# A change to a kernel

A Trainium2 kernel in Tile for eight cores. Each change is traced through the code before it is run; then its result is given, and at the end why.

## The inputs

From the reference program:

~~~python
kernel_name = 'mk_adj_preln_d1_adj_r2_899ddf'
_drawn_inputs = setup_float32
def setup_float32(seed: int=0):
    np.random.seed(seed)
    _w = jnp.asarray
    def _rec_inputs():
        import jax
        import jax.numpy as jnp
        _gk = jax.random.key(0)
        x = 7.22e-05 + 1 * jax.random.normal(jax.random.fold_in(_gk, 1), (4096, 512), jnp.float32)
        _a = jax.random.bernoulli(jax.random.fold_in(_gk, 2), 0.000976562, (4096, 4096))
        _af = _a.astype(jnp.float32)
        adj = _af
        return (x, adj)
    x, adj = _rec_inputs()
    def _L0_gnn_setup():
        import jax, jax.numpy as jnp
        import numpy as np
        N = 4096
        D = 512
        key = jax.random.key(0)
        ks = jax.random.split(key, 13)
        w_scale = 1.0 / np.sqrt(D)
        inp = {'query': jax.random.normal(ks[0], (N, D), dtype=jnp.float32), 'key': jax.random.normal(ks[1], (N, D), dtype=jnp.float32), 'value': jax.random.normal(ks[2], (N, D), dtype=jnp.float32), 'adj_matrix': jax.random.randint(ks[3], (N, N), 0, 2).astype(jnp.float32), 'Wq': jax.random.normal(ks[4], (D, D), dtype=jnp.float32) * w_scale, 'bq': jax.random.normal(ks[5], (D,), dtype=jnp.float32) * 0.01, 'Wk': jax.random.normal(ks[6], (D, D), dtype=jnp.float32) * w_scale, 'bk': jax.random.normal(ks[7], (D,), dtype=jnp.float32) * 0.01, 'Wv': jax.random.normal(ks[8], (D, D), dtype=jnp.float32) * w_scale, 'bv': jax.random.normal(ks[9], (D,), dtype=jnp.float32) * 0.01, 'Wm': jax.random.normal(ks[10], (D, D), dtype=jnp.float32) * w_scale, 'bm': jax.random.normal(ks[11], (D,), dtype=jnp.float32) * 0.01}
        return inp
    _L0_gnn_all = _L0_gnn_setup()
    _L0_gnn_in = {k: v for k, v in _L0_gnn_all.items() if k in ('key', 'value', 'Wq', 'bq', 'Wk', 'bk', 'Wv', 'bv', 'Wm', 'bm')}
    del _L0_gnn_all
    return {'x': x, 'adj': adj, 'L0_gnn_key': _L0_gnn_in['key'], 'L0_gnn_value': _L0_gnn_in['value'], 'L0_gnn_Wq': _L0_gnn_in['Wq'], 'L0_gnn_bq': _L0_gnn_in['bq'], 'L0_gnn_Wk': _L0_gnn_in['Wk'], 'L0_gnn_bk': _L0_gnn_in['bk'], 'L0_gnn_Wv': _L0_gnn_in['Wv'], 'L0_gnn_bv': _L0_gnn_in['bv'], 'L0_gnn_Wm': _L0_gnn_in['Wm'], 'L0_gnn_bm': _L0_gnn_in['bm']}
def setup_float32(seed=0):
    import zlib
    import numpy as np
    out = dict(_drawn_inputs(seed))
    spreads = {}
    factors = {'L0_gnn_bq': 45.838, 'L0_gnn_bk': 64.0, 'L0_gnn_bv': 6.794, 'L0_gnn_bm': 6.348}
    for name, (base, spread) in spreads.items():
        noise = np.random.default_rng([zlib.crc32(name.encode()), seed]).standard_normal(out[name].shape)
        drawn = base * np.exp(spread * noise) if base else spread * noise
        out[name] = jnp.asarray(drawn.astype(out[name].dtype))
    for name, factor in factors.items():
        out[name] = (out[name] * factor).astype(out[name].dtype)
    return out
def setup_inputs():
    return {k: jnp.asarray(v).astype(jnp.bfloat16) for k, v in setup_float32(0).items()}
~~~

## The kernel

This version passes the check below.

~~~python
import contextlib
import ml_dtypes
import numpy as np
import concourse.bass as bass
from concourse import mybir
CORES = ("core_a", "core_b", "hbm")
def input_shard_spec():
    return {
        "x": (CORES, None),
        "adj": (CORES, None),
        "L0_gnn_Wk": (None, CORES),
        "L0_gnn_Wv": (None, ("core_a", "core_b")),
        "L0_gnn_Wm": ("hbm", None),
    }
def kernel(tc, ins, outs):
    nc = tc.nc
    bf = mybir.dt.bfloat16
    f32 = mybir.dt.float32
    ALU = mybir.AluOpType
    ACT = mybir.ActivationFunctionType
    ENG = mybir.EngineType
    P = 128
    N, D = 4096, 512
    NB = 4
    DC = D // P
    W = 1024
    NJ = N // W
    MC = N // P
    H = 256
    E = D // 8
    GROUPS = [list(range(8))]
    DOWN, UP = 1e-9, 1e9
    QS = DOWN / 64.0
    TINY = 1e-5 * DOWN
    u16 = mybir.dt.uint16
    out = outs[0]
    x, adj = ins["x"], ins["adj"]
    key, value = ins["L0_gnn_key"], ins["L0_gnn_value"]
    Wq, bq = ins["L0_gnn_Wq"], ins["L0_gnn_bq"]
    Wk, bk = ins["L0_gnn_Wk"], ins["L0_gnn_bk"]
    Wv, bv = ins["L0_gnn_Wv"], ins["L0_gnn_bv"]
    Wm, bm = ins["L0_gnn_Wm"], ins["L0_gnn_bm"]
    eye = nc.inline_tensor(np.eye(P, dtype=ml_dtypes.bfloat16), name="eye")
    ALL = {ENG.PE, ENG.SP, ENG.Pool, ENG.DVE, ENG.Activation}
    with contextlib.ExitStack() as st:
        const = st.enter_context(tc.sbuf_pool(name="const", bufs=1))
        work = st.enter_context(tc.sbuf_pool(name="work", bufs=2))
        zpool = st.enter_context(tc.sbuf_pool(name="zpool", bufs=3))
        ps_s = st.enter_context(tc.psum_pool(name="ps_s", bufs=1))
        ps_u = st.enter_context(tc.psum_pool(name="ps_u", bufs=2))
        ps_m = st.enter_context(tc.psum_pool(name="ps_m", bufs=2))
        st.enter_context(tc.manual_schedule(engines=ALL))
        def ctile(shape, dt, name, tag=None):
            return const.tile(shape, dt, name=name, tag=tag or name)
        turn = [0]
        def two_banks(shape):
            turn[0] ^= 1
            return ps_s.tile(shape, f32, name=f"ps{turn[0]}")
        x_sb = ctile([P, NB, D], bf, "x_sb")
        xr = x[:, :].rearrange("(b p) d -> p b d", p=P)
        Wq_sb = ctile([P, DC, D], bf, "Wq_sb")
        Wk_sb = ctile([P, DC, E], bf, "Wk_sb")
        Wqr = Wq[:, :].rearrange("(c p) d -> p c d", p=P)
        bcol = [ctile([P, DC], bf, f"bcol{i}") for i in range(3)]
        bm_bc = ctile([P, D], bf, "bm_bc")
        ident = ctile([P, P], bf, "ident")
        partA = ctile([P, DC, E], bf, "partA")
        A = ctile([P, DC, 8, E], bf, "A")
        partb = ctile([P, 1], bf, "partb")
        colb = ctile([P, 8, 1], bf, "colb")
        warm = ctile([P, 512], bf, "warm")
        eps = ctile([P, 1], f32, "eps")
        def load_bias(i, t, eng=nc.gpsimd):
            with nc.allow_non_contiguous_dma(reason="bias columns"):
                eng.dma_start(out=bcol[i][:], in_=t[:].rearrange("(c p) -> p c", p=P))
        nc.sync.dma_start(out=x_sb[:, 0:2, :], in_=xr[:, 0:2, :])
        nc.scalar.dma_start(out=Wk_sb[:], in_=Wk[:, :].rearrange("(c p) d -> p c d", p=P))
        nc.sync.dma_start(out=Wq_sb[:, 0:2, :], in_=Wqr[:, 0:2, :])
        nc.sync.dma_start(out=Wq_sb[:, 2:4, :], in_=Wqr[:, 2:4, :])
        load_bias(0, bq, nc.sync)
        nc.sync.dma_start(out=x_sb[:, 2:4, :], in_=xr[:, 2:4, :])
        keyT = [ctile([P, DC, W], bf, f"keyT{j}") for j in range(NJ)]
        adj_sb = [ctile([P, N], bf, f"adj{b}") for b in range(NB)]
        def load_key(i):
            nc.sync.dma_start_transpose(out=keyT[i // 2][:, :, (i % 2) * 512:(i % 2 + 1) * 512],
                                        in_=key[i * 512:(i + 1) * 512, :])
        def load_adj(b, j, eng=nc.sync):
            js = slice(j * W, (j + 1) * W)
            eng.dma_start(out=adj_sb[b][:, js], in_=adj[b * P:(b + 1) * P, js])
        val = [ctile([P, 8, D], bf, f"val{j}") for j in range(4)]
        WmT = ctile([P, DC, H], bf, "WmT")
        Wv_sb = ctile([P, DC, P], bf, "Wv_sb")
        def load_val(j, eng=nc.sync):
            eng.dma_start(out=val[j][:], in_=value[j * W:(j + 1) * W, :].rearrange("(c p) d -> p c d", p=P))
        nc.vector.memset(warm[:], 0.0)
        nc.vector.memset(eps[:], 1e-5)
        def heat(n):
            for i in range(n):
                pw = ps_u.tile([P, 512], f32, name="pu")
                nc.tensor.matmul(pw[:], warm[:, 0:P], warm[:], start=True, stop=True)
        stats = ctile([P, NB, 6], f32, "stats")
        mv = ctile([P, NB, 2], f32, "mv")
        rstd = ctile([P, NB], f32, "rstd")
        nmr = ctile([P, NB], f32, "nmr")
        hT = ctile([P, DC, D], bf, "hT")
        def norm_stats(bs):
            n = slice(bs[0], bs[-1] + 1)
            for b in bs:
                nc.vector.bn_stats(out=stats[:, b, :], in_=x_sb[:, b, :])
            for b in bs:
                nc.vector.bn_aggr(out=mv[:, b, :], in_=stats[:, b, :])
            nc.scalar.activation(rstd[:, n], mv[:, n, 1], ACT.Sqrt, bias=eps[:])
        def norm_apply(bs):
            n = slice(bs[0], bs[-1] + 1)
            nc.vector.reciprocal(rstd[:, n], rstd[:, n])
            nc.vector.scalar_tensor_tensor(out=nmr[:, n], in0=mv[:, n, 0], scalar=-1.0, in1=rstd[:, n],
                                           op0=ALU.mult, op1=ALU.mult)
            hs = []
            for b in bs:
                h = work.tile([P, D], bf, name="h", bufs=4)
                nc.vector.tensor_scalar(h[:], x_sb[:, b, :], rstd[:, b:b + 1], nmr[:, b:b + 1], op0=ALU.mult, op1=ALU.add)
                hs.append(h)
            return hs
        def flip(b, h, dve):
            pt = ps_m.tile([P, D], bf, name="pt")
            for c in range(DC):
                nc.tensor.transpose(pt[:, c * P:(c + 1) * P], h[:, c * P:(c + 1) * P], ident[:])
            to, at = hT[:, :, b * P:(b + 1) * P], pt[:].rearrange("p (c n) -> p c n", c=DC)
            if dve:
                nc.vector.tensor_scalar(to, at, 0.0, None, op0=ALU.max)
            else:
                nc.scalar.activation(to, at, ACT.Relu)
        with tc.collective(replica_groups=GROUPS, shared_outs=[A[:], colb[:]], sems=2) as cc:
            nc.gpsimd.dma_start(out=ident[:], in_=eye[:, :])
            load_bias(1, bk)
            heat(8)
            norm_stats([0, 1])
            h01 = norm_apply([0, 1])
            pa = [two_banks([P, 2, D]) for _ in range(2)]
            for half in range(2):
                for d in range(DC):
                    for c in (2 * half, 2 * half + 1):
                        nc.tensor.matmul(pa[d // 2][:, d % 2, 0:E], Wq_sb[:, c, d * P:(d + 1) * P], Wk_sb[:, c, :],
                                         start=c == 0, stop=c == DC - 1)
                    if half == 1 and d % 2 == 1:
                        nc.scalar.copy(partA[:, d - 1:d + 1, :], pa[d // 2][:, :, 0:E])
            inc = cc.remote_dma_broadcast_einops(A[:], partA[:], remote_sem=cc.sems[0], repeat="R p c e -> S p c R e")
            pc = ps_m.tile([P, 12], f32, name="pt")
            for k in range(2):
                for c in range(DC):
                    nc.tensor.matmul(pc[k * E:(k + 1) * E, 0:1], Wk_sb[:, c, :], bcol[0][:, c:c + 1],
                                     start=c == 0, stop=c == DC - 1)
            nc.scalar.copy(partb[:], pc[:, 0:1])
            incb = cc.remote_dma_broadcast_einops(colb[:], partb[:], remote_sem=cc.sems[1], repeat="R p f -> S p R f")
            cc.wait_inc(cc.sems[0], inc, acquire=[A[:]])
            cc.wait_inc(cc.sems[1], incb, acquire=[colb[:]])
        load_adj(0, 0, nc.scalar)
        load_adj(1, 0, nc.scalar)
        bq_bc = ctile([P, DC, P], bf, "bq_bc")
        nc.gpsimd.tensor_copy(bq_bc[:], bcol[0][:, :].unsqueeze(2).to_broadcast([P, DC, P]))
        flip(0, h01[0], True)
        flip(1, h01[1], False)
        heat(2)
        norm_stats([2, 3])
        pc = ps_u.tile([P, 8], f32, name="pu")
        for d in range(DC):
            for c in range(DC):
                nc.tensor.matmul(pc[:, d:d + 1], Wq_sb[:, c, d * P:(d + 1) * P], bcol[1][:, c:c + 1], start=c == 0, stop=c == DC - 1)
        for c in range(DC):
            nc.tensor.matmul(pc[:, 4:5], bq_bc[:, c, :], bcol[1][:, c:c + 1], start=c == 0, stop=c == DC - 1)
        heat(3)
        wcol = ctile([P, DC], bf, "wcol")
        nc.vector.tensor_copy(wcol[:], pc[:, 0:4])
        bqk = ctile([P, DC + 1], f32, "bqk")
        nc.vector.tensor_scalar(bqk[:, DC:], pc[:, 4:5], QS, None, op0=ALU.mult)
        h23 = norm_apply([2, 3])
        for k in range(2):
            ks = slice(k * E, (k + 1) * E)
            nc.vector.tensor_scalar(bqk[ks, 0:DC], colb[ks, k::2, 0], QS, None, op0=ALU.mult)
        for j in range(NJ):
            load_key(2 * j)
            if j:
                load_adj(0, j)
            load_key(2 * j + 1)
            if j:
                load_adj(1, j)
            if j == 2:
                load_adj(2, 0)
        load_adj(2, 1)
        nc.sync.dma_start_transpose(out=WmT[:], in_=Wm[:, :])
        nc.sync.dma_start(out=Wv_sb[:], in_=Wv[:, :].rearrange("(c p) d -> p c d", p=P))
        nc.sync.dma_start(out=adj_sb[2][:, 2 * W:], in_=adj[2 * P:3 * P, 2 * W:])
        load_val(0)
        qkT = ctile([P, DC, D], bf, "qkT")
        cst = ctile([P, NB], f32, "cst")
        def query(h2):
            ns = slice(h2 * 2 * P, (h2 + 1) * 2 * P)
            pb = ps_m.tile([P, 2], f32, name="pt")
            for b in (0, 1):
                for c in range(DC):
                    nc.tensor.matmul(pb[:, b:b + 1], hT[:, c, ns.start + b * P:ns.start + (b + 1) * P], wcol[:, c:c + 1],
                                     start=c == 0, stop=c == DC - 1)
            nc.scalar.activation(cst[:, 2 * h2:2 * h2 + 2], pb[:], ACT.Identity, bias=bqk[:, DC:], scale=QS)
            pq = [(ps_m if d % 2 else ps_u).tile([P, 2 * P], f32, name="pt" if d % 2 else "pu") for d in range(DC)]
            for d in range(DC):
                for c in range(DC):
                    nc.tensor.matmul(pq[d][:], A[:, c, 2 * d:2 * d + 2, :].rearrange("p r e -> p (r e)"), hT[:, c, ns], start=c == 0, stop=c == DC - 1)
                if d % 2 == 0:
                    nc.vector.tensor_scalar(qkT[:, d, ns], pq[d][:], QS, bqk[:, d:d + 1], op0=ALU.mult, op1=ALU.add)
                else:
                    nc.scalar.activation(qkT[:, d, ns], pq[d][:], ACT.Identity, bias=bqk[:, d:d + 1], scale=QS)
        zb = [None] * NB
        mx = ctile([P, NB, NJ], f32, "mx")
        nm = ctile([P, NB], bf, "nm")
        sm = ctile([P, NB, NJ], f32, "sm")
        rinv = ctile([P, NB], f32, "rinv")
        def bank_half(ps, b, j, half):
            hs = slice(half * 512, (half + 1) * 512)
            for c in range(DC):
                nc.tensor.matmul(ps[:, hs], qkT[:, c, b * P:(b + 1) * P], keyT[j][:, c, hs],
                                 start=c == 0, stop=c == DC - 1)
        def scores(b, j, how=None):
            ps = two_banks([P, W])
            bank_half(ps, b, j, 0)
            bank_half(ps, b, j, 1)
            masks(b, j, ps, how)
        def masks(b, j, ps, how=None):
            if j == 0:
                zb[b] = zpool.tile([P, N], bf, name="zb") if b < 3 else ctile([P, N], bf, "z3", "keyT0")
            js = slice(j * W, (j + 1) * W)
            s = work.tile([P, W], bf, name="s", bufs=5)
            if how == "dve":
                nc.vector.scalar_tensor_tensor(out=s[:], in0=ps[:], scalar=cst[:, b:b + 1], in1=adj_sb[b][:, js],
                                               op0=ALU.add, op1=ALU.mult)
            else:
                nc.scalar.activation(s[:], ps[:], ACT.Identity, bias=cst[:, b:b + 1])
                eng = nc.gpsimd if how == "pool" else nc.vector
                eng.tensor_tensor(out=s[:], in0=s[:], in1=adj_sb[b][:, js], op=ALU.mult)
            pending.append((b, j, s))
            advance()
        pending = []
        halves = []
        def advance(lag=1):
            new = None
            if len(pending) > lag:
                b, j, t = pending.pop(0)
                m = work.tile([P, W], bf, name="m", bufs=3)
                nc.vector.tensor_scalar(m[:].bitcast(u16), t[:].bitcast(u16), 0x7FFF, None, op0=ALU.bitwise_and)
                new = (b, j, t, m)
            if halves:
                masked()
            if new:
                nc.vector.tensor_scalar(new[3][:], new[3][:], TINY, None, op0=ALU.is_lt)
                halves.append(new)
        def masked():
            b, j, t, m = halves.pop(0)
            js = slice(j * W, (j + 1) * W)
            nc.vector.tensor_tensor_reduce(out=zb[b][:, js], in0=t[:], in1=m[:], scale=UP,
                                           scalar=-3e38 if j == 0 else mx[:, b, j - 1:j],
                                           op0=ALU.subtract, op1=ALU.max, accum_out=mx[:, b, j:j + 1])
            if j == NJ - 1:
                nc.vector.tensor_scalar(nm[:, b:b + 1], mx[:, b, NJ - 1:NJ], -1.0, None, op0=ALU.mult)
        probs_T = [ctile([P, MC, P], bf, f"PT{i}") for i in range(NB)]
        def expo(b, j):
            js = slice(j * W, (j + 1) * W)
            nc.scalar.activation(zb[b][:, js], zb[b][:, js], ACT.Exp, bias=nm[:, b:b + 1], accum_out=sm[:, b, j:j + 1])
            nc.sync.dma_start_transpose(out=probs_T[b][:, j * 8:(j + 1) * 8, :], in_=zb[b][:, js])
        def norm_sum(b):
            nc.vector.reduce_sum(rinv[:, b:b + 1], sm[:, b, :], axis=mybir.AxisListType.X)
            nc.vector.reciprocal(rinv[:, b:b + 1], rinv[:, b:b + 1])
        query(0)
        flip(2, h23[0], True)
        flip(3, h23[1], False)
        query(1)
        spare = ctile([P, 1], f32, "spare")
        nc.scalar.activation(spare[:], eps[:], ACT.Exp)
        pair = [two_banks([P, W]) for _ in range(2)]
        for half in range(2):
            for b in range(2):
                bank_half(pair[b], b, 0, half)
        masks(0, 0, pair[0])
        masks(1, 0, pair[1], "pool")
        load_bias(2, bv)
        nc.gpsimd.dma_start(out=bm_bc[:], in_=bm[:].partition_broadcast(P))
        scores(0, 1, "pool")
        scores(1, 1, "pool")
        scores(0, 2, "pool")
        scores(1, 2, "pool")
        scores(2, 0, "pool")
        scores(2, 1, "pool")
        scores(0, 3)
        advance(0)
        scores(1, 3, "pool")
        advance(0)
        advance(0)
        share = ctile([P, H + 2], bf, "share")
        shares = ctile([P, 8, H + 2], bf, "shares", "adj0")
        pb = ps_m.tile([P, H], f32, name="pt")
        for c in range(DC):
            nc.tensor.matmul(pb[:], Wv_sb[:, c, :], WmT[:, c, :], start=c == 0, stop=c == DC - 1)
        nc.scalar.copy(share[:, 0:H], pb[:])
        pb = ps_m.tile([P, 2], f32, name="pt")
        for k in range(2):
            for c in range(DC):
                nc.tensor.matmul(pb[:, k:k + 1], WmT[:, c, k * P:(k + 1) * P], bcol[2][:, c:c + 1], start=c == 0, stop=c == DC - 1)
        nc.scalar.copy(share[:, H:], pb[:])
        with tc.collective(replica_groups=GROUPS, shared_outs=[shares[:]], sems=1) as cc:
            inc = cc.remote_dma_broadcast_einops(shares[:], share[:], remote_sem=cc.sems[0], repeat="R p f -> S p R f")
            cc.wait_inc(cc.sems[0], inc, acquire=[shares[:]])
        nc.gpsimd.dma_start(out=adj_sb[3][:], in_=adj[3 * P:4 * P, :])
        scores(2, 2, "pool")
        expo(0, 0)
        expo(0, 1)
        scores(2, 3, "dve")
        expo(0, 2)
        expo(0, 3)
        scores(3, 0, "pool")
        load_val(1)
        load_val(2)
        load_val(3)
        expo(1, 0)
        scores(3, 1, "dve")
        expo(1, 1)
        expo(1, 2)
        scores(3, 2, "pool")
        expo(1, 3)
        scores(3, 3, "dve")
        expo(2, 0)
        advance(0)
        advance(0)
        expo(2, 1)
        expo(2, 2)
        expo(2, 3)
        for j in range(NJ):
            expo(3, j)
        every = [ctile([P, 8, D], bf, f"every{b}", f"adj{b + 1}") for b in range(3)]
        last = ctile([P, 8, D], bf, "last", "keyT1")
        outr = out[:, :].rearrange("(r b p) f -> b p r f", r=8, p=P)
        outl = out[:, :].rearrange("(r b p) f -> b p r f", r=8, p=64)
        def attend_first(b):
            uT = work.tile([P, DC, P], bf, name="uT128")
            pu = [ps_u.tile([P, P], f32, name="pu") for _ in range(2)] + [ps_m.tile([P, P], f32, name="pt") for _ in range(2)]
            for m in range(MC):
                for i in range(DC):
                    nc.tensor.matmul(pu[i][:], val[m // 8][:, m % 8, i * P:(i + 1) * P], probs_T[b][:, m, :],
                                     start=m == 0, stop=m == MC - 1)
            for i in range(DC):
                nc.vector.tensor_copy(uT[:, i, :], pu[i][:])
            return uT
        def attend(b, n0, n, engines, after=()):
            uT = work.tile([P, DC, n], bf, name=f"uT{n}")
            for i in range(DC):
                pu = ps_u.tile([P, n], f32, name="pu")
                for m in range(MC):
                    nc.tensor.matmul(pu[:], val[m // 8][:, m % 8, i * P:(i + 1) * P], probs_T[b][:, m, n0:n0 + n],
                                     start=m == 0, stop=m == MC - 1)
                if engines[i] == "v":
                    nc.vector.tensor_copy(uT[:, i, :], pu[:])
                else:
                    nc.scalar.copy(uT[:, i, :], pu[:])
                if i < len(after) and after[i]:
                    after[i]()
            return uT
        def rows(b, p0, n, uT, n0):
            po = ps_m.tile([P, 2, H], f32, name="pt")[p0:p0 + n]
            for c in range(DC):
                nc.tensor.matmul(po, uT[:, c, n0:n0 + n], shares[:, 2 * c:2 * c + 2, 0:H], start=c == 0, stop=c == DC - 1)
            mine = work.tile([P, D], bf, name="mine")[p0:p0 + n]
            nc.vector.scalar_tensor_tensor(out=mine, in0=po.rearrange("p a f -> p (a f)"), scalar=rinv[p0:p0 + n, b:b + 1],
                                           in1=xb[p0:p0 + n, b, :], op0=ALU.mult, op1=ALU.add)
            return mine
        xb = ctile([P, NB, D], bf, "xb", "A")
        brow = ctile([P, D], f32, "brow", "Wq_sb")
        col_bc = ctile([P, 2, 2, P], bf, "col_bc", "bq_bc")
        nc.gpsimd.tensor_copy(col_bc[:], shares[:, 0:2, H:].unsqueeze(3).to_broadcast([P, 2, 2, P]))
        uT0 = attend_first(0)
        pb = ps_m.tile([P, D], f32, name="pt")
        for k in range(4):
            nc.tensor.matmul(pb[:, k * P:(k + 1) * P], col_bc[:, k // 2, k % 2, :], ident[:], start=True, stop=True)
        nc.vector.tensor_tensor(out=brow[:], in0=pb[:], in1=bm_bc[:], op=ALU.add)
        for b in range(NB):
            nc.gpsimd.tensor_tensor(out=xb[:, b, :], in0=x_sb[:, b, :], in1=brow[:], op=ALU.add)
        for b in range(NB):
            norm_sum(b)
        m0 = []
        uT1 = attend(1, 0, P, "ssss", (lambda: m0.append(rows(0, 0, P, uT0, 0)),))
        m0 = m0[0]
        with tc.collective(replica_groups=GROUPS, shared_outs=[e[:] for e in every + [last]], sems=5) as cc:
            def send(k, dst, mine):
                inc = cc.remote_dma_broadcast_einops(dst, mine, remote_sem=cc.sems[k], repeat="R p f -> S p R f")
                cc.wait_inc(cc.sems[k], inc, acquire=[dst])
            def out_block(b, m):
                send(b, every[b][:], m)
                nc.sync.dma_start(out=outr[b], in_=every[b][:])
            def out_rows(b, uT):
                out_block(b, rows(b, 0, P, uT, 0))
            def out_half(i, uT):
                m = rows(3, i * 64, 64, uT, 0)
                send(3 + i, last[i * 64:i * 64 + 64], m)
                nc.sync.dma_start(out=outl[6 + i], in_=last[i * 64:i * 64 + 64])
            out_block(0, m0)
            out_rows(1, uT1)
            uT2 = attend(2, 0, P, "ssss")
            uT3 = attend(3, 0, 64, "ssss", (lambda: out_rows(2, uT2),))
            uT4 = attend(3, 64, 64, "ssss", (lambda: out_half(0, uT3),))
            out_half(1, uT4)
~~~

## The check

Each version is built for the chip and then run in the instruction-level simulator with its race detector on. The run must end, and the outputs must be finite and agree with the reference within bounds. A version can fail by a data race, a semaphore race, a deadlock, NaN or inf, wrong values, a read of memory that it has not written, or a refusal by the build. The simulator fills memory that was never written with NaN and refuses most reads of bytes that still belong to an earlier tile. Tile gives a tile its slot at its first write; tiles of one tag take their slots in the order in which the code first writes them, while other ready work may be reordered; a deadlock over slots is found when the kernel is built. The race detector takes semaphore waits and drains, with what follows from them, as order. Queue order serves between TensorE's matmuls and transposes, except in the row-tile case below; on another engine it does not order a compute instruction's write after an earlier compute instruction's read, whatever the distance. It also counts as data races, when nothing orders them, two engines on one PSUM bank and 32-partition quadrant, reads included; two matmuls from different row tiles of one tiling mode into one bank and quadrant; and two Pool instructions in which different Q7 cores both read or both write the same 16 partitions, the cores being counted from each operand's start partition. A wait on an engine's compute instruction covers its earlier compute instructions. Most reads of SBUF or PSUM bytes last written under another tensor's name are refused, padding included.

## Change 1, to the kernel above

~~~diff
--- before.py
+++ after.py
@@ -103,6 +103,7 @@
         rstd = ctile([P, NB], f32, "rstd")
         nmr = ctile([P, NB], f32, "nmr")
         hT = ctile([P, DC, D], bf, "hT")
+        hn = ctile([P, NB, 2 * (H + 2)], bf, "hn")
         def norm_stats(bs):
             n = slice(bs[0], bs[-1] + 1)
             for b in bs:
@@ -115,17 +116,13 @@
             nc.vector.reciprocal(rstd[:, n], rstd[:, n])
             nc.vector.scalar_tensor_tensor(out=nmr[:, n], in0=mv[:, n, 0], scalar=-1.0, in1=rstd[:, n],
                                            op0=ALU.mult, op1=ALU.mult)
-            hs = []
             for b in bs:
-                h = work.tile([P, D], bf, name="h", bufs=4)
-                nc.vector.tensor_scalar(h[:], x_sb[:, b, :], rstd[:, b:b + 1], nmr[:, b:b + 1], op0=ALU.mult, op1=ALU.add)
-                hs.append(h)
-            return hs
-        def flip(b, h, dve):
-            pt = ps_m.tile([P, D], bf, name="pt")
+                nc.vector.tensor_scalar(hn[:, b, 0:D], x_sb[:, b, :], rstd[:, b:b + 1], nmr[:, b:b + 1],
+                                        op0=ALU.mult, op1=ALU.add)
+        def flip(b, dve, pt):
             for c in range(DC):
-                nc.tensor.transpose(pt[:, c * P:(c + 1) * P], h[:, c * P:(c + 1) * P], ident[:])
-            to, at = hT[:, :, b * P:(b + 1) * P], pt[:].rearrange("p (c n) -> p c n", c=DC)
+                nc.tensor.transpose(pt[:, c * P:(c + 1) * P], hn[:, b, c * P:(c + 1) * P], ident[:])
+            to, at = hT[:, :, b * P:(b + 1) * P], pt.rearrange("p (c n) -> p c n", c=DC)
             if dve:
                 nc.vector.tensor_scalar(to, at, 0.0, None, op0=ALU.max)
             else:
@@ -135,7 +132,7 @@
             load_bias(1, bk)
             heat(8)
             norm_stats([0, 1])
-            h01 = norm_apply([0, 1])
+            norm_apply([0, 1])
             pa = [two_banks([P, 2, D]) for _ in range(2)]
             for half in range(2):
                 for d in range(DC):
@@ -158,9 +155,9 @@
         load_adj(1, 0, nc.scalar)
         bq_bc = ctile([P, DC, P], bf, "bq_bc")
         nc.gpsimd.tensor_copy(bq_bc[:], bcol[0][:, :].unsqueeze(2).to_broadcast([P, DC, P]))
-        flip(0, h01[0], True)
-        flip(1, h01[1], False)
-        heat(2)
+        flip(0, True, ps_m.tile([P, D], bf, name="pt")[:])
+        flip(1, False, ps_m.tile([P, D], bf, name="pt")[:])
+        heat(6)
         norm_stats([2, 3])
         pc = ps_u.tile([P, 8], f32, name="pu")
         for d in range(DC):
@@ -168,47 +165,57 @@
                 nc.tensor.matmul(pc[:, d:d + 1], Wq_sb[:, c, d * P:(d + 1) * P], bcol[1][:, c:c + 1], start=c == 0, stop=c == DC - 1)
         for c in range(DC):
             nc.tensor.matmul(pc[:, 4:5], bq_bc[:, c, :], bcol[1][:, c:c + 1], start=c == 0, stop=c == DC - 1)
-        heat(3)
         wcol = ctile([P, DC], bf, "wcol")
         nc.vector.tensor_copy(wcol[:], pc[:, 0:4])
         bqk = ctile([P, DC + 1], f32, "bqk")
         nc.vector.tensor_scalar(bqk[:, DC:], pc[:, 4:5], QS, None, op0=ALU.mult)
-        h23 = norm_apply([2, 3])
+        norm_apply([2, 3])
         for k in range(2):
             ks = slice(k * E, (k + 1) * E)
             nc.vector.tensor_scalar(bqk[ks, 0:DC], colb[ks, k::2, 0], QS, None, op0=ALU.mult)
-        for j in range(NJ):
-            load_key(2 * j)
-            if j:
-                load_adj(0, j)
-            load_key(2 * j + 1)
-            if j:
-                load_adj(1, j)
-            if j == 2:
-                load_adj(2, 0)
-        load_adj(2, 1)
+        def load_adj_half(b, half, eng=nc.sync):
+            hs = slice(half * 2 * W, (half + 1) * 2 * W)
+            eng.dma_start(out=adj_sb[b][:, hs], in_=adj[b * P:(b + 1) * P, hs])
+        for i in range(4):
+            load_key(i)
+        load_adj(0, 1)
+        load_adj(1, 1)
+        load_key(4)
+        load_adj(2, 0)
+        load_key(5)
+        load_adj(0, 2)
+        load_adj(1, 2)
         nc.sync.dma_start_transpose(out=WmT[:], in_=Wm[:, :])
         nc.sync.dma_start(out=Wv_sb[:], in_=Wv[:, :].rearrange("(c p) d -> p c d", p=P))
-        nc.sync.dma_start(out=adj_sb[2][:, 2 * W:], in_=adj[2 * P:3 * P, 2 * W:])
+        load_key(6)
+        load_adj(2, 1)
+        load_key(7)
+        load_adj(0, 3)
+        load_adj(1, 3)
+        load_adj_half(2, 1)
+        load_adj_half(3, 0)
         load_val(0)
         qkT = ctile([P, DC, D], bf, "qkT")
         cst = ctile([P, NB], f32, "cst")
-        def query(h2):
+        def query(h2, between=None):
             ns = slice(h2 * 2 * P, (h2 + 1) * 2 * P)
-            pb = ps_m.tile([P, 2], f32, name="pt")
+            pq = [(ps_m if d % 2 else ps_u).tile([P, 2 * P], f32, name="pt" if d % 2 else "pu") for d in range(DC)]
+            for d in range(DC):
+                for c in range(DC):
+                    nc.tensor.matmul(pq[d][:], A[:, c, 2 * d:2 * d + 2, :].rearrange("p r e -> p (r e)"), hT[:, c, ns],
+                                     start=c == 0, stop=c == DC - 1)
+                if d % 2 == 0:
+                    nc.vector.tensor_scalar(qkT[:, d, ns], pq[d][:], QS, bqk[:, d:d + 1], op0=ALU.mult, op1=ALU.add)
+                else:
+                    nc.scalar.activation(qkT[:, d, ns], pq[d][:], ACT.Identity, bias=bqk[:, d:d + 1], scale=QS)
+                if d == 1 and between:
+                    between()
+            pb = ps_u.tile([P, 2], f32, name="pu")
             for b in (0, 1):
                 for c in range(DC):
                     nc.tensor.matmul(pb[:, b:b + 1], hT[:, c, ns.start + b * P:ns.start + (b + 1) * P], wcol[:, c:c + 1],
                                      start=c == 0, stop=c == DC - 1)
             nc.scalar.activation(cst[:, 2 * h2:2 * h2 + 2], pb[:], ACT.Identity, bias=bqk[:, DC:], scale=QS)
-            pq = [(ps_m if d % 2 else ps_u).tile([P, 2 * P], f32, name="pt" if d % 2 else "pu") for d in range(DC)]
-            for d in range(DC):
-                for c in range(DC):
-                    nc.tensor.matmul(pq[d][:], A[:, c, 2 * d:2 * d + 2, :].rearrange("p r e -> p (r e)"), hT[:, c, ns], start=c == 0, stop=c == DC - 1)
-                if d % 2 == 0:
-                    nc.vector.tensor_scalar(qkT[:, d, ns], pq[d][:], QS, bqk[:, d:d + 1], op0=ALU.mult, op1=ALU.add)
-                else:
-                    nc.scalar.activation(qkT[:, d, ns], pq[d][:], ACT.Identity, bias=bqk[:, d:d + 1], scale=QS)
         zb = [None] * NB
         mx = ctile([P, NB, NJ], f32, "mx")
         nm = ctile([P, NB], bf, "nm")
@@ -219,12 +226,12 @@
             for c in range(DC):
                 nc.tensor.matmul(ps[:, hs], qkT[:, c, b * P:(b + 1) * P], keyT[j][:, c, hs],
                                  start=c == 0, stop=c == DC - 1)
-        def scores(b, j, how=None):
+        def scores(b, j, how=None, later=False):
             ps = two_banks([P, W])
             bank_half(ps, b, j, 0)
             bank_half(ps, b, j, 1)
-            masks(b, j, ps, how)
-        def masks(b, j, ps, how=None):
+            return masks(b, j, ps, how, later)
+        def masks(b, j, ps, how=None, later=False):
             if j == 0:
                 zb[b] = zpool.tile([P, N], bf, name="zb") if b < 3 else ctile([P, N], bf, "z3", "keyT0")
             js = slice(j * W, (j + 1) * W)
@@ -236,6 +243,8 @@
                 nc.scalar.activation(s[:], ps[:], ACT.Identity, bias=cst[:, b:b + 1])
                 eng = nc.gpsimd if how == "pool" else nc.vector
                 eng.tensor_tensor(out=s[:], in0=s[:], in1=adj_sb[b][:, js], op=ALU.mult)
+            if later:
+                return b, j, s
             pending.append((b, j, s))
             advance()
         pending = []
@@ -268,33 +277,26 @@
         def norm_sum(b):
             nc.vector.reduce_sum(rinv[:, b:b + 1], sm[:, b, :], axis=mybir.AxisListType.X)
             nc.vector.reciprocal(rinv[:, b:b + 1], rinv[:, b:b + 1])
-        query(0)
-        flip(2, h23[0], True)
-        flip(3, h23[1], False)
+        def flips():
+            pt = ps_s.tile([P, 2, 2 * D], bf, name="ps1")
+            flip(2, True, pt[:, 0, 0:D])
+            flip(3, False, pt[:, 1, 0:D])
+        query(0, flips)
         query(1)
         spare = ctile([P, 1], f32, "spare")
         nc.scalar.activation(spare[:], eps[:], ACT.Exp)
-        pair = [two_banks([P, W]) for _ in range(2)]
-        for half in range(2):
-            for b in range(2):
-                bank_half(pair[b], b, 0, half)
-        masks(0, 0, pair[0])
-        masks(1, 0, pair[1], "pool")
+        scores(0, 0)
+        scores(1, 0, "pool")
         load_bias(2, bv)
         nc.gpsimd.dma_start(out=bm_bc[:], in_=bm[:].partition_broadcast(P))
-        scores(0, 1, "pool")
+        scores(0, 1)
         scores(1, 1, "pool")
-        scores(0, 2, "pool")
+        scores(2, 0, "pool")
+        scores(0, 2)
         scores(1, 2, "pool")
-        scores(2, 0, "pool")
-        scores(2, 1, "pool")
-        scores(0, 3)
-        advance(0)
-        scores(1, 3, "pool")
-        advance(0)
-        advance(0)
+        piece = scores(2, 1, "pool", later=True)
         share = ctile([P, H + 2], bf, "share")
-        shares = ctile([P, 8, H + 2], bf, "shares", "adj0")
+        shares = ctile([P, 8, H + 2], bf, "shares", "hn")
         pb = ps_m.tile([P, H], f32, name="pt")
         for c in range(DC):
             nc.tensor.matmul(pb[:], Wv_sb[:, c, :], WmT[:, c, :], start=c == 0, stop=c == DC - 1)
@@ -307,46 +309,59 @@
         with tc.collective(replica_groups=GROUPS, shared_outs=[shares[:]], sems=1) as cc:
             inc = cc.remote_dma_broadcast_einops(shares[:], share[:], remote_sem=cc.sems[0], repeat="R p f -> S p R f")
             cc.wait_inc(cc.sems[0], inc, acquire=[shares[:]])
-        nc.gpsimd.dma_start(out=adj_sb[3][:], in_=adj[3 * P:4 * P, :])
+        scores(0, 3)
+        advance(0)
+        scores(1, 3, "pool")
+        advance(0)
+        expo(0, 0)
         scores(2, 2, "pool")
-        expo(0, 0)
+        pending.append(piece)
         expo(0, 1)
-        scores(2, 3, "dve")
+        scores(2, 3, "pool")
+        load_val(1)
         expo(0, 2)
+        scores(3, 0, "pool")
         expo(0, 3)
-        scores(3, 0, "pool")
-        load_val(1)
+        load_adj_half(3, 1)
         load_val(2)
-        load_val(3)
         expo(1, 0)
         scores(3, 1, "dve")
         expo(1, 1)
+        load_val(3)
         expo(1, 2)
+        def attend_part(b, pu, m0, m1):
+            for m in range(m0, m1):
+                for i in range(DC):
+                    nc.tensor.matmul(pu[i], val[m // 8][:, m % 8, i * P:(i + 1) * P], probs_T[b][:, m, :],
+                                     start=m == 0, stop=m == MC - 1)
+        def attend_end(pu):
+            uT = work.tile([P, DC, P], bf, name="uT128")
+            for i in range(DC):
+                nc.vector.tensor_copy(uT[:, i, :], pu[i])
+            return uT
+        pu0 = [ps_u.tile([P, P], f32, name="pu")[:] for _ in range(2)] + [ps_m.tile([P, P], f32, name="pt")[:] for _ in range(2)]
+        attend_part(0, pu0, 0, 16)
         scores(3, 2, "pool")
         expo(1, 3)
         scores(3, 3, "dve")
         expo(2, 0)
         advance(0)
+        expo(2, 1)
         advance(0)
-        expo(2, 1)
         expo(2, 2)
         expo(2, 3)
         for j in range(NJ):
             expo(3, j)
+        attend_part(0, pu0, 16, 24)
+        pu1 = [two_banks([P, 2, D]) for _ in range(2)]
+        pu1 = [pu1[i // 2][:, i % 2, 0:P] for i in range(DC)]
+        attend_part(1, pu1, 0, 16)
+        attend_part(0, pu0, 24, 32)
+        uT0 = attend_end(pu0)
         every = [ctile([P, 8, D], bf, f"every{b}", f"adj{b + 1}") for b in range(3)]
         last = ctile([P, 8, D], bf, "last", "keyT1")
         outr = out[:, :].rearrange("(r b p) f -> b p r f", r=8, p=P)
         outl = out[:, :].rearrange("(r b p) f -> b p r f", r=8, p=64)
-        def attend_first(b):
-            uT = work.tile([P, DC, P], bf, name="uT128")
-            pu = [ps_u.tile([P, P], f32, name="pu") for _ in range(2)] + [ps_m.tile([P, P], f32, name="pt") for _ in range(2)]
-            for m in range(MC):
-                for i in range(DC):
-                    nc.tensor.matmul(pu[i][:], val[m // 8][:, m % 8, i * P:(i + 1) * P], probs_T[b][:, m, :],
-                                     start=m == 0, stop=m == MC - 1)
-            for i in range(DC):
-                nc.vector.tensor_copy(uT[:, i, :], pu[i][:])
-            return uT
         def attend(b, n0, n, engines, after=()):
             uT = work.tile([P, DC, n], bf, name=f"uT{n}")
             for i in range(DC):
@@ -373,7 +388,6 @@
         brow = ctile([P, D], f32, "brow", "Wq_sb")
         col_bc = ctile([P, 2, 2, P], bf, "col_bc", "bq_bc")
         nc.gpsimd.tensor_copy(col_bc[:], shares[:, 0:2, H:].unsqueeze(3).to_broadcast([P, 2, 2, P]))
-        uT0 = attend_first(0)
         pb = ps_m.tile([P, D], f32, name="pt")
         for k in range(4):
             nc.tensor.matmul(pb[:, k * P:(k + 1) * P], col_bc[:, k // 2, k % 2, :], ident[:], start=True, stop=True)
@@ -382,9 +396,10 @@
             nc.gpsimd.tensor_tensor(out=xb[:, b, :], in0=x_sb[:, b, :], in1=brow[:], op=ALU.add)
         for b in range(NB):
             norm_sum(b)
-        m0 = []
-        uT1 = attend(1, 0, P, "ssss", (lambda: m0.append(rows(0, 0, P, uT0, 0)),))
-        m0 = m0[0]
+        attend_part(1, pu1, 16, 24)
+        m0 = rows(0, 0, P, uT0, 0)
+        attend_part(1, pu1, 24, 32)
+        uT1 = attend_end(pu1)
         with tc.collective(replica_groups=GROUPS, shared_outs=[e[:] for e in every + [last]], sems=5) as cc:
             def send(k, dst, mine):
                 inc = cc.remote_dma_broadcast_einops(dst, mine, remote_sem=cc.sems[k], repeat="R p f -> S p R f")
@@ -399,8 +414,7 @@
                 send(3 + i, last[i * 64:i * 64 + 64], m)
                 nc.sync.dma_start(out=outl[6 + i], in_=last[i * 64:i * 64 + 64])
             out_block(0, m0)
-            out_rows(1, uT1)
-            uT2 = attend(2, 0, P, "ssss")
+            uT2 = attend(2, 0, P, "ssss", (lambda: out_rows(1, uT1),))
             uT3 = attend(3, 0, 64, "ssss", (lambda: out_rows(2, uT2),))
             uT4 = attend(3, 64, 64, "ssss", (lambda: out_half(0, uT3),))
             out_half(1, uT4)
~~~

### Trace

1. The diff, in order.
- `hn` [P, 4, 516] bf16 in `const` replaces the four `h` tiles of `work`; `norm_apply` writes `hn[:, b, 0:D]`; `flip` takes a PSUM access pattern.
- `heat(2)` becomes `heat(6)`, and `heat(3)` goes.
- The sync-queue loads are reordered; `adj_sb[3]` arrives as two halves.
- `query` does `pq` first, calls `between`, then puts `pb` in `ps_u`.
- `scores`/`masks` gain `later`, which returns (b, j, s) without appending it or advancing.
- `flips` uses one bf16 tile of tag `ps1`.
- The score order changes; `piece` is (2, 1), held back; `shares` moves from tag `adj0` to `hn`.
- The collective moves ahead of (0, 3); `pending.append(piece)` follows `scores(2, 2)`.
- `attend_first` is split into `attend_part`/`attend_end`, with `pu1` in `ps_s`; the tail is rearranged.

2. `hn`/`shares`. Both are 4·516·2 = 8·258·2 = 4128 bytes. Is any byte of `shares` read under the name `hn`? The broadcast writes all 8 × 258 columns, and `cc.wait_inc(cc.sems[0], inc, acquire=[shares[:]])` precedes the reads. The last reads of `hn` are the transposes in `flips`, earlier in the code. This closes.

3. Space, since the total is near about 208 KiB.
- `keyT`, `adj`, `val`, `PT`: 4 × 32768 = 131072.
- `x_sb`, `Wq_sb`, `A`, `hT`, `qkT`: 20480. `hn`: 4128.
- `Wk_sb`, `partA`: 1024. `bm_bc`, `warm`, `bq_bc`, `Wv_sb`: 4096. `ident`: 256. `WmT`: 2048. `share`: 516.
- `s`: 10240. `m`: 6144. `uT128`, `uT64`, `mine`: 5120. `zb`: 24576.
- The sum is 209700, plus well under 1 KiB of small tiles. The old `h` took 4096, so growth is 32 bytes. It fits.

4. `flips`. `pt` is [P, 2, 1024] bf16, 4096 bytes, two banks, the size of `ps1`. `flip(2, ...)` uses bank 0 and `flip(3, ...)` bank 1, so VectorE on the first does not share a bank with TensorE on the second. A bf16 transpose with unit step and even runs starting on a 4-byte boundary lands each element at its own address, by the Trainium skill's PSUM page. `hT` columns 256..511 are written while `query(0)` reads 0..255. It closes.

5. `query`. First writes of `pu` run pq[0], pq[2], pb. `pb` needs pq[0] drained, and its `tensor_scalar` into `qkT` is earlier in the code. `cst` is written before the first `masks`. It closes.

6. Loads. `adj_sb[0]` and `[1]` get j = 1, 2, 3, and j = 0 on the scalar queue. `adj_sb[2]` gets 0, 1 and its second half. `adj_sb[3]` gets its first half early and its second before `scores(3, 2)`. Keys 0..7 and `val` 0..3 are all loaded before use. It closes.

7. The pipeline by hand, numbering the `s` tiles in order of writing: 1=(0,0), 2=(1,0), 3=(0,1), 4=(1,1), 5=(2,0), 6=(0,2), 7=(1,2), 8=(2,1) held.
- After 1: pending [1]. After 2: 1 popped, halves [1]. After 3: 2 popped, `masked` on 1.
- After 7: 6 popped, `masked` on 5, halves [6], pending [7].
- 8 is returned to `piece`.
- 9=(0,3): 7 popped, `masked` on 6. `advance(0)`: 9 popped, `masked` on 7.
- 10=(1,3): pending [10] is not above lag 1; `masked` on 9 sets `nm[0]`. `advance(0)`: 10 goes to halves.
- `expo(0, 0)` finds `nm[0]` set.

8. Does the held piece rejoin in order? 11=(2,2): pending [11], nothing popped, `masked` on 10. Then `pending.append(piece)` gives [11, 8]. 12=(2,3): pending [11, 8, 12]; 11 is popped first. 13=(3,0): pending [8, 12, 13]; 8 is popped and `masked` runs on 11. That instruction reads `scalar=... mx[:, b, j - 1:j]` with b = 2, j = 2, so `mx[:, 2, 1:2]`. Its only writer is `accum_out=mx[:, b, j:j + 1]` of `masked` for (2, 1), which is tile 8 and runs one call later. `mx` has its own tag and no memset, so that column was never written when it is read.

9. Does the drain still empty the queue? Step 8 leaves one entry more in pending than before.
- 14=(3,1): 12 popped, `masked` on 8, pending [13, 14].
- 15=(3,2): 13 popped, `masked` on 12, which sets `nm[2]`; pending [14, 15].
- 16=(3,3): 14 popped, `masked` on 13, pending [15, 16].
- First `advance(0)`: 15 popped, `masked` on 14. Second: 16 popped, `masked` on 15, halves [16].
- No further `advance` follows, so `masked` never runs for (3, 3).

So `nm[:, 3:4]` is never written, although `expo(3, j)` takes it as bias. `zb[3][:, 3072:]`, tag `keyT0`, is never written as `z3`, so `expo(3, 3)` reads bytes still belonging to `keyT0`.

10. Do the `s` slots deadlock first? At the write of 13 the live tiles are 8, 11 and 12, so with 13 four of five are held. With slots taken from a free pool this closes. A strict rotation would make 13 wait on 8, but a free pool is what Tile uses. `m` holds at most two of three.

11. `pu0` holds both `pu` and both `pt` banks across the last scores, which use only `ps_s`. `pu1` then takes both `ps_s` tiles, one group per bank. `uT0` is drained before `pb` for `brow` needs `pt`. The second collective still precedes every `expo` transpose in the code. No deadlock appears.

12. Weighing. The early read of `mx[:, 2, 1:2]` is fixed by VectorE program order and so happens on every schedule. After it come the unwritten `nm[:, 3:4]` and the stale `keyT0` bytes, equally certain. The simulator holds NaN in the first two; the fault itself is a read of memory never written. The forecast is a failure of that kind.

Verdict before the run: it reads memory that it has not written, or goes out of bounds (chance of passing: 3 in 100).

### Result

The version read memory that it had not written, or went out of bounds.

~~~text
concourse.bass_interp.WorkerFailure: Worker process crashed during simulation: 3 (exit code 1), 8 (exit code 1)
Worker 3 raised RuntimeError: Attempt to read data for sbuf tensor mx_307 (id: 45) accessed memory that's uninitialized
(The other workers' errors are in this exception's `raised`, and on stderr.)
~~~

## Trying a fix

Step 8 found this fault: `mx_307`, the tensor `mx`, is read at `mx[:, 2, 1:2]` before its writer runs. A repair must put `piece` ahead of tile 11, `(2, 2)`, in `pending`; that also removes the extra entry behind step 9. Nothing else enters the queue out of order.

~~~diff
--- before.py
+++ after.py
@@ -315,6 +315,6 @@
         advance(0)
         expo(0, 0)
+        pending.append(piece)
         scores(2, 2, "pool")
-        pending.append(piece)
         expo(0, 1)
         scores(2, 3, "pool")
~~~

Call 11 now pops 8 and runs `masked` on 10; call 12 runs it on 8, call 13 on 11, call 14 on 12. Call 16 leaves one pending entry, so two `advance(0)` calls finish 15 and 16 and set `nm[3]` before its `expo`. At most four of five `s` tiles are live, and space is unchanged. The main risk is a fault hidden in the rearranged tail or the earlier collective; the counts favour a pass. Chance of passing: 90 in 100.

The patched version passed the check.

The run confirms the order and the drain in the simulator; the patched version was not run on a chip. The patch cures the fault by moving one line, adds no wait and keeps the held piece, the early collective and the split attention. The message names `mx_307` but no column, so `mx[:, 2, 1:2]` comes from the replay of the queue.

## Why change 1 failed

The rule comes from the code: `masked` for (b, j) with j > 0 starts from the maximum that only `masked` for (b, j-1) writes, so the pieces of one b must enter `pending` in order of j. Before the change, `scores(2, 1, "pool")` appended at once, ahead of (2,2).

A chip would be harmed (not run): the code starts a maximum from leftover bytes, never masks (3,3), and gives `expo(3, j)` an unwritten `nm[:, 3:4]`.

The trace in hindsight. Step 8 decided it. The result agrees, though worker 8's message is not shown. Step 3's total recounts to 209700 and step 9's drain to halves [16]. The second fault in step 9, `nm[:, 3:4]` and the last quarter of `zb[3]`, never came to a message of its own; it is absent from the patched version, where pending enters the end one entry shorter and (3,3) is finished. Step 10's doubt about slots is settled for the failing version, since it was built and simulated. The pass of the patched version supports steps 2 to 6 and 11.

To carry over. When a change holds back an item of a software pipeline whose steps carry a running value, replay the queue by hand: the item must rejoin ahead of the one that reads its result, and the final drain calls must still empty the queue.
